# A change to a kernel

A Trainium2 kernel in raw Bass. Each change is traced through the code before it is run; then its result is given, and at the end why.

## The inputs

From the reference program:

~~~python
kernel_name = 'mk_gnn_resnorm_d1_gnn_r8_02b777'
_drawn_inputs = setup_inputs
def setup_inputs(seed: int=0):
    np.random.seed(seed)
    _w = jnp.asarray
    def _rec_inputs():
        import jax
        import jax.numpy as jnp
        _gk = jax.random.key(seed)
        x = -0.000202 + 1 * jax.random.normal(jax.random.fold_in(_gk, 1), (12500, 128), jnp.float32)
        src = jax.random.randint(jax.random.fold_in(_gk, 2), (400000,), 0, 12500, jnp.int32)
        dst = jnp.minimum((12500 * jax.random.uniform(jax.random.fold_in(_gk, 3), (400000,)) ** 2.0).astype(jnp.int32), 99999)
        _o = jnp.argsort(dst, stable=True)
        src = src[_o]
        dst = dst[_o]
        return (x, src, dst)
    x, src, dst = _rec_inputs()
    def _L0_gnn_setup():
        import jax, jax.numpy as jnp
        import numpy as np
        N_NODES = 6250
        N_EDGES = 100000
        D_MODEL = 128
        N_HEAD = 8
        key = jax.random.key(seed)
        k1, k2, k3, k4, k5 = jax.random.split(key, 5)
        scale = 1.0 / np.sqrt(D_MODEL)
        return {'embeds': jax.random.normal(k1, (N_NODES, D_MODEL), dtype=jnp.float32), 'edge_index': jax.random.randint(k2, (2, N_EDGES), 0, N_NODES, dtype=jnp.int64), 'qTrans': jax.random.normal(k3, (D_MODEL, D_MODEL), dtype=jnp.float32) * scale, 'kTrans': jax.random.normal(k4, (D_MODEL, D_MODEL), dtype=jnp.float32) * scale, 'vTrans': jax.random.normal(k5, (D_MODEL, D_MODEL), dtype=jnp.float32) * scale, 'ln_scale': jnp.ones((D_MODEL,), dtype=jnp.float32), 'ln_bias': jnp.zeros((D_MODEL,), dtype=jnp.float32)}
    _L0_gnn_all = _L0_gnn_setup()
    _L0_gnn_in = {k: v for k, v in _L0_gnn_all.items() if k in ('qTrans', 'kTrans', 'vTrans', 'ln_scale', 'ln_bias')}
    del _L0_gnn_all
    return {'x': x, 'src': src, 'dst': dst, 'L0_gnn_qTrans': _L0_gnn_in['qTrans'], 'L0_gnn_kTrans': _L0_gnn_in['kTrans'], 'L0_gnn_vTrans': _L0_gnn_in['vTrans'], 'L0_gnn_ln_scale': _L0_gnn_in['ln_scale'], 'L0_gnn_ln_bias': _L0_gnn_in['ln_bias']}
def setup_inputs(seed=0):
    import zlib
    import numpy as np
    out = dict(_drawn_inputs(seed))
    spreads = {'L0_gnn_ln_scale': (1.0, 0.2), 'L0_gnn_ln_bias': (0.0, 0.1)}
    factors = {}
    for name, (base, spread) in spreads.items():
        noise = np.random.default_rng([zlib.crc32(name.encode()), seed]).standard_normal(out[name].shape)
        drawn = base * np.exp(spread * noise) if base else spread * noise
        out[name] = jnp.asarray(drawn.astype(out[name].dtype))
    for name, factor in factors.items():
        out[name] = (out[name] * factor).astype(out[name].dtype)
    return out
~~~

## The kernel

This version passes the check below. Parts that the changes do not touch are left out, as marked.

~~~python
import concourse.bass as bass
from concourse import mybir
from contextlib import ExitStack
P = 128
NODES, EDGES, D, H = 12500, 400000, 128, 8
HD = D // H
NB = -(-NODES // P)
TAIL = NODES - (NB - 1) * P
ROW = 4096
LOG_ROW, LOG_P = 12, 7
FULL_ROWS = EDGES // ROW
REST = EDGES - FULL_ROWS * ROW
SENT_ROW = FULL_ROWS + 1
BPR = 4
PAIR = 2 * P
SENT_COLS = BPR * PAIR
PADB = BPR * (P - SENT_ROW)
assert PADB >= NB and P * ROW >= EDGES
LOC_SHIFT, BLK_SHIFT = 14, 22
KEY_BASE = 1 << 29
SENT_BIT = P << LOC_SHIFT
NO_BLOCK = P - 1
G = 4
PAIRS = -(-EDGES // PAIR) + NB
TILES = -(-2 * PAIRS // (4 * G)) * 4 * G
QUADS = TILES // G
ITERS = QUADS // 4
WD = D + H
KV = 2 * D
ORDER = [0, 4, 1, 5, 2, 6, 3, 7]
CH = 512
XC = 7
NCH = NB // XC
assert NCH * XC == NB
def flat(t, part_elems, off, dims):
    dims = [d for d in dims if d[1] > 1] or [[1, 1]]
    return bass.AP(t, off, [[part_elems, P]] + dims)
def bcast(v):
    return bass.AP(v.tensor, v.offset, [[0, P], [1, D]])
def build(nc, x, src, dst, wq, wk, wv, ln_scale, ln_bias, out):
    f32, bf16, i32 = mybir.dt.float32, mybir.dt.bfloat16, mybir.dt.int32
    ALU, ACT, AX = mybir.AluOpType, mybir.ActivationFunctionType, mybir.AxisListType
    ET = mybir.EngineType
    ctx = ExitStack()
    with ctx:
        def sb(name, shape, dt):
            return ctx.enter_context(nc.sbuf_tensor(name, shape, dt))
        def sem(name):
            return ctx.enter_context(nc.semaphore(name))
        kv_dram = nc.dram_tensor("kv_rows", [NB * P, KV], f32, kind="Internal").ap()
        q_nodes = sb("q_nodes", [P, NB * D], f32)
        acc = sb("acc", [P, NB * WD], f32)
        keys = sb("keys", [P, 2 * ROW], f32)
        blk_pack = sb("blk_pack", [1, QUADS], i32)
        kv = sb("kv", [P, 4, G, KV], f32)
        prod = sb("prod", [P, G * D], f32)
        wgt = sb("wgt", [P, 2, G, WD], f32)
        onehot = sb("onehot", [P, 4, G * P], bf16)
        onehot32 = sb("onehot32", [P, 2, G * P], f32)
# ... lines 60 to 70 left out
        key_const = sb("key_const", [P, 1], i32)
        sign_i = sb("sign_i", [P, LOG_P], i32)
        sign = sb("sign", [P, LOG_P], f32)
        blk_base = sb("blk_base", [P, 1], f32)
        last_step = sb("last_step", [P, 1], f32)
        small_i = sb("small_i", [P, 2], i32)
        src_in = acc[:, 0:ROW].bitcast(i32)
        dst_in = acc[:, ROW:2 * ROW].bitcast(i32)
# ... lines 79 to 88 left out
        cnt_i = prod[:, P:2 * P].bitcast(i32)
        pad = onehot32[:, 1, 2 * P:2 * P + PADB]
        padsel = onehotT[:, :, :].rearrange("p a b -> p (a b)")[:, 0:BPR * PADB].rearrange("p (i b) -> p i b", i=BPR)
        cut = att[:, 0, 0:BPR]
        cut_raw = att[:, 0, BPR:2 * BPR]
        kv_flat = kv[:, :, :, :].rearrange("p a b c -> p (a b c)")
        blk_row = kv_flat[0:1, 0:TILES].bitcast(i32)
        s_col = kv_flat[:, 2 * XC * D:2 * XC * D + SENT_COLS]
        s_val = kv_flat[:, 2 * XC * D + SENT_COLS:2 * XC * D + 2 * SENT_COLS]
        s_step = onehot32[:, :, :].rearrange("p a b -> p (a b)")
        assert 2 * XC * D + 2 * SENT_COLS <= 4 * G * KV and SENT_COLS <= 2 * G * P
        psum = ctx.enter_context(nc.psum_tensor("psum", [P, 8 * CH], f32))
        def bank(n):
            return psum[:, n * CH:(n + 1) * CH]
        consts = sem("consts")
        const_v = sem("const_v")
# ... lines 105 to 109 left out
        chain_v = sem("dve_step")
        chain_p = sem("pool_step")
        counted, totals = sem("counted"), sem("totals")
        cuts_ready, sents_ready, sents_in = sem("cuts_ready"), sem("sents_ready"), sem("sents_in")
        sort11 = sem("rows_before_sentinels")
        xt_psum, xt_sb, proj, qkv_sb, q_stored = (sem(n) for n in ("xt_psum", "xt_sb", "projected", "kv_in_sbuf", "q_in_sbuf"))
        kv_out = [sem("kv_stored_0"), sem("kv_stored_1")]
        c_sorted, c_flipped, c_moved = sem("chunk_sorted"), sem("chunk_flipped"), sem("chunk_moved")
# ... lines 118 to 121 left out
        att_done, w_done, acc_done = sem("att_clipped"), sem("weighted"), sem("accumulated")
# ... lines 123 to 129 left out
        block = ctx.enter_context(nc.Block())
        def side(buf):
            return buf * ROW
        NTR = 2 * LOG_P + 1
        def plan():
            steps = [("rows", k, j) for k in range(1, LOG_ROW) for j in range(k - 1, -1, -1)]
            steps.append(("sentinels", 0, 0))
            steps += [("rows", LOG_ROW, j) for j in range(LOG_ROW - 1, -1, -1)]
            n = 0
            for k in range(LOG_ROW + 1, LOG_ROW + LOG_P + 1):
                steps.append(("flip", n, k))
                steps += [("cols", k, j) for j in range(k - 1, LOG_ROW - 1, -1)]
                steps.append(("flip", n + 1, k))
                least = LOG_P + 1 if k == LOG_ROW + LOG_P else 0
                steps += [("rows", k, j) for j in range(LOG_ROW - 1, least - 1, -1)]
                n += 2
            steps.append(("flip", n, 0))
            return steps
        PLAN = plan()
        def buffers():
            at, found = 0, []
            for kind, _, _ in PLAN:
                found.append(at)
                if kind != "sentinels":
                    at = 1 - at
            return found + [at]
        BUF = buffers()
        FLIPS = [(s, PLAN[s][1], PLAN[s][2]) for s in range(len(PLAN)) if PLAN[s][0] == "flip"]
        assert len(FLIPS) == NTR
        SENT_BUF = BUF[PLAN.index(("sentinels", 0, 0))]
        END = BUF[-1]
        IDX = 1 - END
        tiles_i = keys[:, side(END):side(END) + TILES].bitcast(i32)
        idx_i = keys[:, side(IDX):side(IDX) + TILES].bitcast(i32)
        def quad_columns(q):
            both = keys[:, :].bitcast(i32).rearrange("p (two c) -> p two c", two=2)
            return both[:, :, bass.ds(q * G, G)]
        FIRST_IS_IDX = IDX == 0
        R_IDX, R_LOC = (0, 1) if FIRST_IS_IDX else (1, 0)
        def seg(j, pair):
            return bank(4 + 2 * (j % 2) + pair)[:, 0:WD]
        CLAMPED = "each packed block is the minimum of itself and NB - 1, taken on the chip"
        def packed_blocks(engine, first_quad, n):
            return nc.values_load_multi_w_load_instructions(blk_pack[0:1, bass.ds(first_quad, n)], engines=(engine,),
                                                            min_val=0, max_val=(1 << 2 * LOG_P) - 1,
                                                            skip_runtime_bounds_check_because=CLAMPED)[1]
        def block_of(packed, pair):
            field = (packed >> LOG_P) if pair else packed & (P - 1)
            return nc.s_assert_within(field, 0, NB - 1, skip_runtime_bounds_check_because=CLAMPED)
        FIN = NCH
        SLOT = ROW // 2
        def res(u):
            return keys[:, u * SLOT:u * SLOT + XC * D].rearrange("p (b d) -> p b d", b=XC)
        def res_b(u):
            return keys[:, u * SLOT + XC * D:u * SLOT + 2 * XC * D].rearrange("p (b d) -> p b d", b=XC)
        STAT = 21
        assert 2 * XC * D + XC * STAT <= SLOT
        def stat(u):
            return keys[:, u * SLOT + 2 * XC * D:u * SLOT + 2 * XC * D + XC * STAT].rearrange("p (b s) -> p b s", b=XC)
# ... lines 189 to 192 left out
        def _(sp):
# ... lines 194 to 205 left out
            def load_x(c, nblocks, into, slot, done):
                rows = x[bass.ds(c * XC * P, nblocks * P), :]
                sp.dma_start(into[:, slot, 0:nblocks, :], rows.rearrange("(b p) d -> p b d", p=P)).then_inc(done, 16)
            load_x(0, XC, xs, 0, x_in[0])
            load_x(1, XC, xs, 1, x_in[1])
            def prep(i, last, before_last):
                for u in range(2 * XC):
                    b = i * (2 * XC) + u
                    sp.wait_ge(qkv_sb, b + 1)
                    sp.dma_start(kv_dram[bass.ds(b * P, P), :], kv_out_buf[:, u % 2, :]).then_inc(kv_out[u % 2], 16)
                    if u % XC == XC - 1 and not last:
                        c = 2 * i + (2 if u < XC else 3)
                        sp.wait_ge(xt_psum, b + 1)
                        n = XC - 1 if before_last and u >= XC else XC
                        load_x(c, n, xs, u // XC, x_in[u // XC])
            sp.wait_ge(sents_ready, 1)
            sp.wait_ge(sort11, 1)
            sp.dma_start(keys[SENT_ROW:P, side(SENT_BUF):side(SENT_BUF) + SENT_COLS],
                         s_val[SENT_ROW:P, :]).then_inc(sents_in, 16)
            with sp.Fori(0, NCH // 2 - 2) as i:
                prep(i, False, False)
            prep(NCH // 2 - 2, False, True)
            prep(NCH // 2 - 1, True, False)
            sp.wait_ge(w_done, QUADS)
            sp.dma_start(scale_bc, bcast(ln_scale)).then_inc(sc_in, 16)
            sp.dma_start(bias_bc, bcast(ln_bias)).then_inc(sc_in, 16)
            def load_again(c, u, full, old):
                if old:
                    sp.wait_ge(res2, c - 3)
                rows = XC if full else XC - 1
                load_x(c, rows, xs4, u, xf_in[u])
# ... lines 237 to 258 left out
        def _(pool):
            steps = [0]
            def link(ins):
                steps[0] += 1
                ins.then_inc(chain_p, 1)
                pool.wait_ge(chain_p, steps[0])
            pool.memset(src_in[96:P, :], NO_BLOCK * P).then_inc(fill, 1)
            pool.wait_ge(fill, 1)
            pool.memset(dst_in[96:P, :], SENT_BIT).then_inc(fill, 1)
            pool.wait_ge(fill, 2)
            pool.memset(x_tail[:, :], 0.0).then_inc(consts, 1)
# ... lines 270 to 275 left out
            link(pool.affine_select(out=ident[:, :], in_=ident[:, :], compare_op=ALU.not_equal, fill=1.0, base=0,
                                    pattern=[[-1, P]], channel_multiplier=1))
            link(pool.tensor_copy(ident16[:, :], ident[:, :]))
            link(pool.iota(cnt_i[:, 0:P], [[1, P]], base=0, channel_multiplier=0))
            link(pool.tensor_copy(iota16[:, :], cnt_i[:, 0:P]))
            link(pool.iota(cnt_i[:, 0:NB + 1], [[-P, NB + 1]], base=0, channel_multiplier=0))
            link(pool.tensor_copy(thr, cnt_i[:, 0:NB + 1]))
# ... lines 283 to 291 left out
            link(pool.tensor_copy(blk_base[:, :], small_i[:, 0:1]))
            pool.tensor_copy(last_step[:, :], small_i[:, 1:2]).then_inc(consts, 1)
            pool.wait_ge(consts, 3)
            def settle():
                pool.sem_inc(settled_p, 1)
            pool.wait_ge(cuts_ready, 1)
            lo = 96
            col, val = s_col[lo:P, :], s_val[lo:P, :]
            link(pool.iota(col.bitcast(i32), [[1, SENT_COLS]], base=0, channel_multiplier=0))
            link(pool.tensor_copy(val, col.bitcast(i32)))
            link(pool.tensor_copy(col, val))
            link(pool.tensor_scalar(val, col, cut[lo:P, 0:1], blk_base[lo:P, :], ALU.is_ge, ALU.add))
            link(pool.tensor_scalar(s_step[lo:P, :], col, cut[lo:P, 1:2], None, ALU.is_ge))
            link(pool.tensor_tensor(val, val, s_step[lo:P, :], ALU.add))
            link(pool.tensor_scalar(s_step[lo:P, :], col, cut[lo:P, 2:3], None, ALU.is_ge))
            link(pool.tensor_tensor(val, val, s_step[lo:P, :], ALU.add))
            link(pool.tensor_scalar(s_step[lo:P, :], col, cut[lo:P, 3:4], last_step[lo:P, :], ALU.is_ge, ALU.mult))
            link(pool.tensor_tensor(val, val, s_step[lo:P, :], ALU.add))
            link(pool.tensor_scalar(col.bitcast(i32), val, float(1 << BLK_SHIFT), float(KEY_BASE + SENT_BIT), ALU.mult, ALU.add))
            pool.tensor_scalar(val, col, sign[lo:P, 0:1], None, ALU.mult).then_inc(sents_ready, 1)
            pool.wait_ge(sents_ready, 1)
            pool.memset(acc[:, :], 0.0).then_inc(acc_zero, 1)
            pool.wait_ge(acc_zero, 1)
            base = steps[0]
            for s in range(2):
                pool.wait_ge(kv_out[s], 16 * (NB // 2))
            def gather(i, first):
                for j in range(4):
                    q = i * 4 + j
# ... lines 321 to 332 left out
            def bc(v, n=XC):
                return v.unsqueeze(1).to_broadcast([P, n, D])
# ... lines 335 to 352 left out
            def count(t):
                act.activation(junk[:, 0:E2], src_cnt, ACT.Sign, bias=thr[:, bass.ds(t, 1)], scale=1.0,
                               accum_out=cnt[:, bass.ds(t, 1)]).then_inc(counted, 1)
                act.wait_ge(counted, t)
# ... lines 357 to 423 left out
            def steps(i, first, last):
                for j in range(4):
                    s = i * 4 + j
                    if not last:
                        copy_ring(s + 4, j, i * (16 * G) + 16 * G)
                    expand(s, j, first and j < 2)
                    if not (last and j == 3):
                        exps(s + 1, j + 1, first and j == 0)
                    if not (last and j >= 1):
                        move_T(s + 3, j + 3, False)
# ... lines 434 to 437 left out
            def root(u, o, var, std, c):
                act.wait_ge(var, c + 1)
                act.activation(stat(u)[:, :, o + 2], stat(u)[:, :, o + 1], ACT.Sqrt).then_inc(std, 1)
# ... lines 441 to 466 left out
        def _(pe):
# ... lines 468 to 507 left out
            def transposes(q, j, first2):
# ... lines 509 to 511 left out
                for t in range(G):
                    ins = pe.transpose(bank(j % 2)[:, t * P // 2:(t + 1) * P // 2].bitcast(bf16),
                                       onehot[:, j % 4, t * P:(t + 1) * P], ident16[:, :])
                ins.then_inc(t_ready, 1)
            def gather_q(q, j, packed, first2):
                pe.wait_ge(ohT_ready, q + 1)
                if not first2:
                    pe.wait_ge(att_done, q - 1)
                for t in range(G):
                    if t % 2 == 0:
                        at = block_of(packed, t // 2) * D
                    ins = pe.matmul(bank(2 + j % 2)[:, t * D:(t + 1) * D], onehotT[:, j % 2, t * P:(t + 1) * P],
                                    q_nodes[:, bass.ds(at, D)], start=True, stop=True)
                ins.then_inc(q_ready, 1)
            def segment_sum(q, j, first2):
                pe.wait_ge(w_done, q + 1)
                pe.wait_ge(oh32_ready, q + 1)
                if not first2:
                    pe.wait_ge(acc_done, (q - 1) * 2)
                for t in range(G):
                    ins = pe.matmul(seg(j, t // 2), onehot32[:, j % 2, t * P:(t + 1) * P], wgt[:, j % 2, t, :],
                                    start=(t % 2 == 0), stop=(t % 2 == 1))
                ins.then_inc(seg_ready, 1)
            early = packed_blocks(ET.PE, 0, 2)
            for q in range(3):
                transposes(q, q, q < 2)
                if q < 2:
                    gather_q(q, q, early[q], True)
            def steps(i, first, last):
                later = packed_blocks(ET.PE, i * 4 + 2, 2 if last else 4)
                for j in range(4):
                    s = i * 4 + j
                    if not (last and j >= 2):
                        gather_q(s + 2, j + 2, later[j], False)
                    if not (last and j >= 1):
                        transposes(s + 3, j + 3, False)
                    if not (first and j == 0):
                        segment_sum(s - 1, j + 3, first and j <= 2)
# ... lines 550 to 555 left out
        def _(dve):
            steps_v = [0]
            def link(ins):
                steps_v[0] += 1
                ins.then_inc(chain_v, 1)
                dve.wait_ge(chain_v, steps_v[0])
            dve.wait_ge(chain_p, 1)
            for m in range(LOG_P):
                link(dve.tensor_scalar(sign_i[:, m:m + 1], part_no[:, :], m, 1, ALU.logical_shift_right, ALU.bitwise_and))
            link(dve.tensor_scalar(sign[:, :], sign_i[:, :], -2.0, 1.0, ALU.mult, ALU.add))
            link(dve.tensor_scalar(key_const[:, :], part_no[:, :], 31, KEY_BASE, ALU.logical_shift_left, ALU.bitwise_or))
            first = keys[:, side(BUF[0]):side(BUF[0]) + ROW].bitcast(i32)
            other = keys[:, side(1 - BUF[0]):side(1 - BUF[0]) + ROW].bitcast(i32)
            dve.wait_ge(src_in_s, 48)
            link(dve.tensor_scalar(first, src_in, (P - 1) << LOG_P, BLK_SHIFT - LOG_P, ALU.bitwise_and, ALU.logical_shift_left))
            link(dve.tensor_scalar(other, src_in, P - 1, LOC_SHIFT, ALU.bitwise_and, ALU.logical_shift_left))
            link(dve.tensor_tensor(first, first, other, ALU.bitwise_or))
            dve.wait_ge(dst_in_s, 48)
            link(dve.tensor_tensor(other, first, dst_in, ALU.bitwise_or))
            link(dve.tensor_scalar(first, other, key_const[:, 0:1], None, ALU.bitwise_or))
            def exchange(to, at, k, j, negated=False, c=None, width=CH):
                o = 0 if c is None else c * width
                n = ROW if c is None else width
                if k is None:
                    dims = mins = maxs = [[2 << j, n >> (j + 1)], [1, 1 << j]]
                else:
                    rest = [[2 << j, 1 << (k - 1 - j)], [1, 1 << j]]
                    hi = [2 << k, n >> (k + 1)]
                    dims = [hi, [1 << k, 2]] + rest
                    mins = [hi, [(1 << k) + (1 << j), 2]] + rest
                    maxs = [hi, [(1 << k) - (1 << j), 2]] + rest
                if k is not None and n >> (k + 1) > 1 and k - 1 - j > 0 and j > 0:
                    for r, first_op, second_op in ((0, ALU.min, ALU.max), (1 << k, ALU.max, ALU.min)):
                        own = [hi] + rest
                        a, b = (flat(keys, 2 * ROW, at + o + r + h, own) for h in (0, 1 << j))
                        dve.tensor_tensor(flat(keys, 2 * ROW, to + o + r, own), a, b, first_op)
                        ins = dve.tensor_tensor(flat(keys, 2 * ROW, to + o + r + (1 << j), own), a, b, second_op)
                    return ins
                a = flat(keys, 2 * ROW, at + o, dims)
                b = flat(keys, 2 * ROW, at + o + (1 << j), dims)
                low = flat(keys, 2 * ROW, to + o, mins)
                high = flat(keys, 2 * ROW, to + o + (1 << j), maxs)
                if negated:
                    runs = [(0, ALU.min, ALU.max)] if k is None else [(0, ALU.min, ALU.max), (1 << k, ALU.max, ALU.min)]
                    for r, first_op, second_op in runs:
                        ab = [[2 << j, n >> (j + 1)] if k is None else [2 << k, n >> (k + 1)], [1, 1 << j]]
                        lo_at, lo_to = at + o + r, to + o + r
                        a, b = (flat(keys, 2 * ROW, lo_at + h, ab) for h in (0, 1 << j))
                        dve.scalar_tensor_tensor(flat(keys, 2 * ROW, lo_to, ab), b, -1.0, a, ALU.mult, first_op)
                        ins = dve.scalar_tensor_tensor(flat(keys, 2 * ROW, lo_to + (1 << j), ab), b, -1.0, a, ALU.mult, second_op)
                    return ins
                dve.tensor_tensor(low, a, b, ALU.min)
                return dve.tensor_tensor(high, a, b, ALU.max)
            def exchange_halves(to, at, c):
                a, b = (keys[:, at + h + c * CH:at + h + (c + 1) * CH] for h in (0, ROW // 2))
                dve.tensor_tensor(keys[:, to + c * CH:to + (c + 1) * CH], a, b, ALU.min)
                return dve.tensor_tensor(keys[:, to + ROW // 2 + c * CH:to + ROW // 2 + (c + 1) * CH], a, b, ALU.max)
            def cut_rows():
                dve.wait_ge(totals, 1)
                dve.wait_ge(consts, 3)
                tot = padsel.rearrange("p i b -> p (i b)")[:, 0:NB + 1]
                link(dve.tensor_copy(tot, bank(4)[:, 0:NB + 1]))
                link(dve.tensor_tensor(cnt_f[:, 0:NB], tot[:, 0:NB], tot[:, 1:NB + 1], ALU.subtract))
                link(dve.tensor_scalar(cnt_i[:, 0:NB], cnt_f[:, 0:NB], 0.5, None, ALU.mult))
                link(dve.tensor_scalar(cnt_i[:, 0:NB], cnt_i[:, 0:NB], PAIR - 1, None, ALU.bitwise_and))
                link(dve.tensor_scalar(cnt_i[:, 0:NB], cnt_i[:, 0:NB], -1.0, float(PAIR), ALU.mult, ALU.add))
                link(dve.tensor_scalar(cnt_i[:, 0:NB], cnt_i[:, 0:NB], PAIR - 1, None, ALU.bitwise_and))
                link(dve.tensor_copy(pad[:, 0:NB], cnt_i[:, 0:NB]))
                link(dve.tensor_tensor(padsel, mask, pad.unsqueeze(1).to_broadcast([P, BPR, PADB]), ALU.mult))
                link(dve.tensor_reduce(cut_raw, padsel, AX.X, ALU.add))
                link(dve.tensor_copy(cut[:, 0:1], cut_raw[:, 0:1]))
                for i in range(1, BPR):
                    ins = dve.tensor_tensor(cut[:, i:i + 1], cut[:, i - 1:i], cut_raw[:, i:i + 1], ALU.add)
                    if i < BPR - 1:
                        link(ins)
                ins.then_inc(cuts_ready, 1)
            for s, (kind, k, j) in enumerate(PLAN):
                at, to = side(BUF[s]), side(BUF[s + 1])
                if kind == "sentinels":
                    dve.nop().then_inc(sort11, 1)
                    dve.wait_ge(sents_in, 16)
                    continue
                if kind == "flip":
                    continue
                direction = k if kind == "rows" and k < LOG_ROW else None
# ... lines 641 to 650 left out
                elif chunked_in or chunked_out:
                    for pos, c in enumerate(ORDER):
# ... lines 653 to 655 left out
                        if chunked_out:
                            ins.then_inc(c_sorted, 1)
                    if not chunked_out:
                        link(ins)
                else:
                    link(exchange(to, at, direction, jj))
                if (k, j) == (LOG_ROW - 1, 6):
                    cut_rows()
            dve.wait_ge(c_moved, 8 * NTR)
            link(dve.tensor_scalar(blk_row[:, :], tiles_i[0:1, :], BLK_SHIFT, P - 1, ALU.logical_shift_right, ALU.bitwise_and))
            link(dve.tensor_scalar(blk_row[:, :], blk_row[:, :], float(NB - 1), None, ALU.min))
            by_quad = blk_row[:, :].rearrange("p (q g) -> p g q", g=G)
            link(dve.tensor_scalar(blk_pack[:, :], by_quad[:, 2, :], LOG_P, None, ALU.logical_shift_left))
            link(dve.tensor_tensor(blk_pack[:, :], blk_pack[:, :], by_quad[:, 0, :], ALU.bitwise_or))
            link(dve.tensor_scalar(idx_i, tiles_i, (1 << LOC_SHIFT) - 1, None, ALU.bitwise_and))
            dve.tensor_scalar(tiles_i, tiles_i, LOC_SHIFT, 2 * P - 1, ALU.logical_shift_right, ALU.bitwise_and).then_inc(decoded, 1)
            dve.wait_ge(decoded, 1)
            dve.wait_ge(acc_zero, 1)
            base_v = steps_v[0]
            def onehots(q, j, first):
                dve.wait_ge(ring_ready, q + 1)
                if not first:
                    dve.wait_ge(t_ready, q - 3)
                    dve.wait_ge(oh32_ready, q - 3)
                oh = onehot[:, j % 4, :].rearrange("p (g n) -> p g n", g=G)
                dve.tensor_tensor(oh, iota16[:, :].unsqueeze(1).to_broadcast([P, G, P]),
                                  ring[:, j % 4, R_LOC, :].unsqueeze(2).to_broadcast([P, G, P]), ALU.is_equal
                                  ).then_inc(oh_ready, 1)
            def products(q, j, arrived):
                dve.wait_ge(gathered[j % 4], arrived)
                dve.wait_ge(q_ready, q + 1)
                p = prod[:, :].rearrange("p (g d) -> p g d", g=G)
                ps = bank(2 + j % 2).rearrange("p (g d) -> p g d", g=G)
                dve.tensor_tensor(p, kv[:, j % 4, :, 0:D], ps, ALU.mult).then_inc(chain_v, 1)
            def reduce_heads(q, j):
                dve.wait_ge(chain_v, base_v + 2 * q + 1)
                dve.tensor_reduce(att[:, j % 2, :], prod[:, :].rearrange("p (gh e) -> p gh e", e=HD), AX.X, ALU.add
                                  ).then_inc(chain_v, 1)
            def clip(q, j):
                dve.wait_ge(chain_v, base_v + 2 * q + 2)
                dve.tensor_scalar(att[:, j % 2, :], att[:, j % 2, :], -10.0, 10.0, ALU.max, ALU.min).then_inc(att_done, 1)
            def weight(q, j, first2):
                dve.wait_ge(exp_ready, q + 1)
                w = wgt[:, j % 2, :, 0:D].rearrange("p g (h e) -> p g h e", h=H)
                v = kv[:, j % 4, :, D:KV].rearrange("p g (h e) -> p g h e", h=H)
                e = wgt[:, j % 2, :, D:WD].unsqueeze(3).to_broadcast([P, G, H, HD])
                dve.tensor_tensor(w, v, e, ALU.mult).then_inc(w_done, 1)
            def accumulate(q, j, t, packed, first):
                if t == 0:
                    dve.wait_ge(seg_ready, q + 1)
                if not (first and t == 0):
                    dve.wait_ge(acc_done, q * 2 + t)
                a = acc[:, bass.ds(block_of(packed, t) * WD, WD)]
                dve.tensor_tensor(a, a, seg(j, t), ALU.add).then_inc(acc_done, 1)
            for q in range(3):
                onehots(q, q, True)
# ... lines 712 to 714 left out
            def steps(i, first, last):
                for j in range(4):
                    s = i * 4 + j
                    old = not (first and j < 2)
                    new = not (last and j == 3)
                    if not (first and j == 0):
                        weight(s - 1, j + 3, False)
                    if not (last and j >= 1):
                        onehots(s + 3, j + 3, first and j == 0)
                    if new:
                        products(s + 1, j + 1, (i + (j + 1) // 4) * 64 + 64)
                    if j == 0:
                        packed = packed_blocks(ET.DVE, 0, 2) if first else packed_blocks(ET.DVE, i * 4 - 2, 4)
                    def add(t):
                        if old:
                            accumulate(s - 2, j + 2, t, packed[j - 2 if first else j], first and j == 2)
                    add(0)
                    if new:
                        reduce_heads(s + 1, j + 1)
                    add(1)
                    if new:
                        clip(s + 1, j + 1)
            steps(0, True, False)
            with dve.Fori(1, ITERS - 1) as i:
                steps(i, False, False)
            steps(ITERS - 1, False, True)
            weight(QUADS - 1, 3, False)
            packed = packed_blocks(ET.DVE, QUADS - 2, 2)
            for n in range(2):
                for t in range(2):
                    accumulate(QUADS - 2 + n, n, t, packed[n], False)
            dve.wait_ge(acc_done, QUADS * 2)
            STEPS_1, STEPS_2 = 7, 3
            def stats(a, u, o, eps, chain, at, done):
                for b in range(XC):
                    ins = dve.bn_stats(stat(u)[:, b, o - 6:o], a[:, b, :])
                ins.then_inc(chain, 1)
                dve.wait_ge(chain, at + 1)
                dve.sem_inc(settled_v, 1)
                for b in range(XC):
                    ins = dve.bn_aggr(stat(u)[:, b, o:o + 2], stat(u)[:, b, o - 6:o])
                ins.then_inc(chain, 1)
                dve.wait_ge(chain, at + 2)
                dve.tensor_scalar(stat(u)[:, :, o + 1], stat(u)[:, :, o + 1], eps, None, ALU.add).then_inc(done, 1)
            def coefs(u, o, std, coef, chain, at, c):
                dve.wait_ge(std, c + 1)
                dve.reciprocal(stat(u)[:, :, o + 3], stat(u)[:, :, o + 2]).then_inc(chain, 1)
# ... lines 762 to 782 left out
            def second(c, u):
                dve.wait_ge(res2, c + 1)
                stats(res_b(u), u, 16, 1e-5, chain_2, c * STEPS_2, var2)
# ... lines 786 to 803 left out
_INS = ["x", "src", "dst", "L0_gnn_qTrans", "L0_gnn_kTrans", "L0_gnn_vTrans", "L0_gnn_ln_scale", "L0_gnn_ln_bias"]
POOL_CONSTS = 10
def kernel(**inputs):
# ... lines 807 to 812 left out
    for name in _INS:
        a = _np.ascontiguousarray(inputs[name])
        arrays[f"in_{name}"] = a
        args.append(nc.dram_tensor(f"in_{name}", a.shape, _mybir.dt.from_np(a.dtype), kind="ExternalInput").ap())
    args.append(nc.dram_tensor("out_0", (NODES, D), _mybir.dt.float32, kind="ExternalOutput").ap())
# ... lines 818 to 821 left out
~~~

## The check

Each version is built for the chip and then run in the instruction-level simulator with its race detector on. The run must end, and the outputs must be finite and agree with the reference within bounds. A version can fail by a data race, a semaphore race, a deadlock, NaN or inf, wrong values, a read of memory that it has not written, or a refusal by the build. The simulator fills memory that was never written with NaN and refuses most reads of bytes that still belong to an earlier tile. The race detector takes semaphore waits and drains, with what follows from them, as order. Queue order serves between TensorE's matmuls and transposes, except in the row-tile case below; on another engine it does not order a compute instruction's write after an earlier compute instruction's read, whatever the distance. It also counts as data races, when nothing orders them, two engines on one PSUM bank and 32-partition quadrant, reads included; two matmuls from different row tiles of one tiling mode into one bank and quadrant; and two Pool instructions in which different Q7 cores both read or both write the same 16 partitions, the cores being counted from each operand's start partition. A wait on an engine's compute instruction covers its earlier compute instructions. Most reads of SBUF or PSUM bytes last written under another tensor's name are refused, padding included.

## Change 1, to the kernel above

~~~diff
--- before.py
+++ after.py
@@ -12,17 +12,16 @@
 REST = EDGES - FULL_ROWS * ROW
 SENT_ROW = FULL_ROWS + 1
 BPR = 4
-PAIR = 2 * P
-SENT_COLS = BPR * PAIR
+SENT_COLS = BPR * P
 PADB = BPR * (P - SENT_ROW)
 assert PADB >= NB and P * ROW >= EDGES
 LOC_SHIFT, BLK_SHIFT = 14, 22
 KEY_BASE = 1 << 29
-SENT_BIT = P << LOC_SHIFT
+SENT_BIT = 1 << LOC_SHIFT
 NO_BLOCK = P - 1
 G = 4
-PAIRS = -(-EDGES // PAIR) + NB
-TILES = -(-2 * PAIRS // (4 * G)) * 4 * G
+FULL = (EDGES + NB * (P - 1)) // P
+TILES = -(-FULL // (4 * G)) * 4 * G
 QUADS = TILES // G
 ITERS = QUADS // 4
 WD = D + H
@@ -32,9 +31,9 @@
 XC = 7
 NCH = NB // XC
 assert NCH * XC == NB
-def flat(t, part_elems, off, dims):
+def flat(t, part_elems, off, dims, rows=P):
     dims = [d for d in dims if d[1] > 1] or [[1, 1]]
-    return bass.AP(t, off, [[part_elems, P]] + dims)
+    return bass.AP(t, off, [[part_elems, rows]] + dims)
 def bcast(v):
     return bass.AP(v.tensor, v.offset, [[0, P], [1, D]])
 def build(nc, x, src, dst, wq, wk, wv, ln_scale, ln_bias, out):
@@ -93,10 +92,10 @@
         cut_raw = att[:, 0, BPR:2 * BPR]
         kv_flat = kv[:, :, :, :].rearrange("p a b c -> p (a b c)")
         blk_row = kv_flat[0:1, 0:TILES].bitcast(i32)
-        s_col = kv_flat[:, 2 * XC * D:2 * XC * D + SENT_COLS]
-        s_val = kv_flat[:, 2 * XC * D + SENT_COLS:2 * XC * D + 2 * SENT_COLS]
+        s_rank = kv_flat[:, 2 * XC * D:2 * XC * D + 2 * SENT_COLS]
+        s_val = kv_flat[:, 2 * XC * D + 2 * SENT_COLS:2 * XC * D + 4 * SENT_COLS]
         s_step = onehot32[:, :, :].rearrange("p a b -> p (a b)")
-        assert 2 * XC * D + 2 * SENT_COLS <= 4 * G * KV and SENT_COLS <= 2 * G * P
+        assert 2 * XC * D + 4 * SENT_COLS <= 4 * G * KV and 2 * SENT_COLS <= 2 * G * P
         psum = ctx.enter_context(nc.psum_tensor("psum", [P, 8 * CH], f32))
         def bank(n):
             return psum[:, n * CH:(n + 1) * CH]
@@ -111,7 +110,7 @@
         chain_p = sem("pool_step")
         counted, totals = sem("counted"), sem("totals")
         cuts_ready, sents_ready, sents_in = sem("cuts_ready"), sem("sents_ready"), sem("sents_in")
-        sort11 = sem("rows_before_sentinels")
+        sents_free = sem("sentinels_place_free")
         xt_psum, xt_sb, proj, qkv_sb, q_stored = (sem(n) for n in ("xt_psum", "xt_sb", "projected", "kv_in_sbuf", "q_in_sbuf"))
         kv_out = [sem("kv_stored_0"), sem("kv_stored_1")]
         c_sorted, c_flipped, c_moved = sem("chunk_sorted"), sem("chunk_flipped"), sem("chunk_moved")
@@ -132,15 +131,13 @@
             return buf * ROW
         NTR = 2 * LOG_P + 1
         def plan():
-            steps = [("rows", k, j) for k in range(1, LOG_ROW) for j in range(k - 1, -1, -1)]
-            steps.append(("sentinels", 0, 0))
-            steps += [("rows", LOG_ROW, j) for j in range(LOG_ROW - 1, -1, -1)]
+            steps = [("rows", k, j) for k in range(1, LOG_ROW + 1) for j in range(k - 1, -1, -1)]
             n = 0
             for k in range(LOG_ROW + 1, LOG_ROW + LOG_P + 1):
                 steps.append(("flip", n, k))
                 steps += [("cols", k, j) for j in range(k - 1, LOG_ROW - 1, -1)]
                 steps.append(("flip", n + 1, k))
-                least = LOG_P + 1 if k == LOG_ROW + LOG_P else 0
+                least = LOG_P if k == LOG_ROW + LOG_P else 0
                 steps += [("rows", k, j) for j in range(LOG_ROW - 1, least - 1, -1)]
                 n += 2
             steps.append(("flip", n, 0))
@@ -150,13 +147,14 @@
             at, found = 0, []
             for kind, _, _ in PLAN:
                 found.append(at)
-                if kind != "sentinels":
-                    at = 1 - at
+                at = 1 - at
             return found + [at]
         BUF = buffers()
         FLIPS = [(s, PLAN[s][1], PLAN[s][2]) for s in range(len(PLAN)) if PLAN[s][0] == "flip"]
         assert len(FLIPS) == NTR
-        SENT_BUF = BUF[PLAN.index(("sentinels", 0, 0))]
+        CUTS_AT = PLAN.index(("rows", LOG_ROW, 10))
+        SENTS_AT = PLAN.index(("rows", LOG_ROW, 2))
+        SENT_BUF = BUF[SENTS_AT + 1]
         END = BUF[-1]
         IDX = 1 - END
         tiles_i = keys[:, side(END):side(END) + TILES].bitcast(i32)
@@ -166,16 +164,17 @@
             return both[:, :, bass.ds(q * G, G)]
         FIRST_IS_IDX = IDX == 0
         R_IDX, R_LOC = (0, 1) if FIRST_IS_IDX else (1, 0)
-        def seg(j, pair):
-            return bank(4 + 2 * (j % 2) + pair)[:, 0:WD]
+        def seg(j, t):
+            return bank(4 + 2 * (j % 2) + t // 2)[:, (t % 2) * WD:(t % 2 + 1) * WD]
         CLAMPED = "each packed block is the minimum of itself and NB - 1, taken on the chip"
         def packed_blocks(engine, first_quad, n):
             return nc.values_load_multi_w_load_instructions(blk_pack[0:1, bass.ds(first_quad, n)], engines=(engine,),
-                                                            min_val=0, max_val=(1 << 2 * LOG_P) - 1,
+                                                            min_val=0, max_val=(1 << G * LOG_P) - 1,
                                                             skip_runtime_bounds_check_because=CLAMPED)[1]
-        def block_of(packed, pair):
-            field = (packed >> LOG_P) if pair else packed & (P - 1)
-            return nc.s_assert_within(field, 0, NB - 1, skip_runtime_bounds_check_because=CLAMPED)
+        def places(packed, width):
+            fields = [(packed >> (LOG_P * t)) & (P - 1) if t < G - 1 else packed >> (LOG_P * t) for t in range(G)]
+            return [nc.snap(nc.s_assert_within(f, 0, NB - 1, skip_runtime_bounds_check_because=CLAMPED) * width)
+                    for f in fields]
         FIN = NCH
         SLOT = ROW // 2
         def res(u):
@@ -219,9 +218,10 @@
                         n = XC - 1 if before_last and u >= XC else XC
                         load_x(c, n, xs, u // XC, x_in[u // XC])
             sp.wait_ge(sents_ready, 1)
-            sp.wait_ge(sort11, 1)
-            sp.dma_start(keys[SENT_ROW:P, side(SENT_BUF):side(SENT_BUF) + SENT_COLS],
-                         s_val[SENT_ROW:P, :]).then_inc(sents_in, 16)
+            sp.wait_ge(sents_free, 1)
+            ends = keys[SENT_ROW:P, side(SENT_BUF):side(SENT_BUF) + ROW]
+            sp.dma_start(ends[:, 0:SENT_COLS], s_val[SENT_ROW:P, 0:SENT_COLS]).then_inc(sents_in, 16)
+            sp.dma_start(ends[:, ROW - SENT_COLS:ROW], s_val[SENT_ROW:P, SENT_COLS:2 * SENT_COLS]).then_inc(sents_in, 16)
             with sp.Fori(0, NCH // 2 - 2) as i:
                 prep(i, False, False)
             prep(NCH // 2 - 2, False, True)
@@ -276,7 +276,7 @@
             link(pool.affine_select(out=ident[:, :], in_=ident[:, :], compare_op=ALU.not_equal, fill=1.0, base=0,
                                     pattern=[[-1, P]], channel_multiplier=1))
             link(pool.tensor_copy(ident16[:, :], ident[:, :]))
-            link(pool.iota(cnt_i[:, 0:P], [[1, P]], base=0, channel_multiplier=0))
+            link(pool.iota(cnt_i[:, 0:P], [[2, P]], base=0, channel_multiplier=0))
             link(pool.tensor_copy(iota16[:, :], cnt_i[:, 0:P]))
             link(pool.iota(cnt_i[:, 0:NB + 1], [[-P, NB + 1]], base=0, channel_multiplier=0))
             link(pool.tensor_copy(thr, cnt_i[:, 0:NB + 1]))
@@ -294,21 +294,28 @@
             pool.wait_ge(consts, 3)
             def settle():
                 pool.sem_inc(settled_p, 1)
+            lo = 96
+            rank, val = s_rank[lo:P, :], s_val[lo:P, :]
+            left, right = (s_val[lo:P, h * SENT_COLS:(h + 1) * SENT_COLS] for h in range(2))
+            link(pool.iota(left.bitcast(i32), [[1, SENT_COLS]], base=SENT_COLS, channel_multiplier=0))
+            link(pool.iota(right.bitcast(i32), [[-1, SENT_COLS]], base=2 * SENT_COLS - 1, channel_multiplier=0))
+            link(pool.tensor_copy(rank, val.bitcast(i32)))
+            pool.wait_ge(const_v, 1)
+            for h in range(2):
+                side_sign = sign[lo:P, 0:1]
+                half = s_rank[lo:P, h * SENT_COLS:(h + 1) * SENT_COLS]
+                link(pool.tensor_scalar(s_step[lo:P, 0:1], side_sign, float(-SENT_COLS if h == 0 else SENT_COLS), None, ALU.mult))
+                link(pool.tensor_scalar(half, half, s_step[lo:P, 0:1], None, ALU.add))
             pool.wait_ge(cuts_ready, 1)
-            lo = 96
-            col, val = s_col[lo:P, :], s_val[lo:P, :]
-            link(pool.iota(col.bitcast(i32), [[1, SENT_COLS]], base=0, channel_multiplier=0))
-            link(pool.tensor_copy(val, col.bitcast(i32)))
-            link(pool.tensor_copy(col, val))
-            link(pool.tensor_scalar(val, col, cut[lo:P, 0:1], blk_base[lo:P, :], ALU.is_ge, ALU.add))
-            link(pool.tensor_scalar(s_step[lo:P, :], col, cut[lo:P, 1:2], None, ALU.is_ge))
+            link(pool.tensor_scalar(val, rank, cut[lo:P, 0:1], blk_base[lo:P, :], ALU.is_ge, ALU.add))
+            link(pool.tensor_scalar(s_step[lo:P, :], rank, cut[lo:P, 1:2], None, ALU.is_ge))
             link(pool.tensor_tensor(val, val, s_step[lo:P, :], ALU.add))
-            link(pool.tensor_scalar(s_step[lo:P, :], col, cut[lo:P, 2:3], None, ALU.is_ge))
+            link(pool.tensor_scalar(s_step[lo:P, :], rank, cut[lo:P, 2:3], None, ALU.is_ge))
             link(pool.tensor_tensor(val, val, s_step[lo:P, :], ALU.add))
-            link(pool.tensor_scalar(s_step[lo:P, :], col, cut[lo:P, 3:4], last_step[lo:P, :], ALU.is_ge, ALU.mult))
+            link(pool.tensor_scalar(s_step[lo:P, :], rank, cut[lo:P, 3:4], last_step[lo:P, :], ALU.is_ge, ALU.mult))
             link(pool.tensor_tensor(val, val, s_step[lo:P, :], ALU.add))
-            link(pool.tensor_scalar(col.bitcast(i32), val, float(1 << BLK_SHIFT), float(KEY_BASE + SENT_BIT), ALU.mult, ALU.add))
-            pool.tensor_scalar(val, col, sign[lo:P, 0:1], None, ALU.mult).then_inc(sents_ready, 1)
+            link(pool.tensor_scalar(rank.bitcast(i32), val, float(1 << BLK_SHIFT), float(KEY_BASE + SENT_BIT), ALU.mult, ALU.add))
+            pool.tensor_scalar(val, rank, sign[lo:P, 0:1], None, ALU.mult).then_inc(sents_ready, 1)
             pool.wait_ge(sents_ready, 1)
             pool.memset(acc[:, :], 0.0).then_inc(acc_zero, 1)
             pool.wait_ge(acc_zero, 1)
@@ -514,23 +521,21 @@
                                        onehot[:, j % 4, t * P:(t + 1) * P], ident16[:, :])
                 ins.then_inc(t_ready, 1)
             def gather_q(q, j, packed, first2):
+                at = places(packed, D)
                 pe.wait_ge(ohT_ready, q + 1)
                 if not first2:
                     pe.wait_ge(att_done, q - 1)
                 for t in range(G):
-                    if t % 2 == 0:
-                        at = block_of(packed, t // 2) * D
                     ins = pe.matmul(bank(2 + j % 2)[:, t * D:(t + 1) * D], onehotT[:, j % 2, t * P:(t + 1) * P],
-                                    q_nodes[:, bass.ds(at, D)], start=True, stop=True)
+                                    q_nodes[:, bass.ds(at[t], D)], start=True, stop=True)
                 ins.then_inc(q_ready, 1)
             def segment_sum(q, j, first2):
                 pe.wait_ge(w_done, q + 1)
                 pe.wait_ge(oh32_ready, q + 1)
                 if not first2:
-                    pe.wait_ge(acc_done, (q - 1) * 2)
+                    pe.wait_ge(acc_done, (q - 1) * G)
                 for t in range(G):
-                    ins = pe.matmul(seg(j, t // 2), onehot32[:, j % 2, t * P:(t + 1) * P], wgt[:, j % 2, t, :],
-                                    start=(t % 2 == 0), stop=(t % 2 == 1))
+                    ins = pe.matmul(seg(j, t), onehot32[:, j % 2, t * P:(t + 1) * P], wgt[:, j % 2, t, :], start=True, stop=True)
                 ins.then_inc(seg_ready, 1)
             early = packed_blocks(ET.PE, 0, 2)
             for q in range(3):
@@ -562,20 +567,18 @@
             dve.wait_ge(chain_p, 1)
             for m in range(LOG_P):
                 link(dve.tensor_scalar(sign_i[:, m:m + 1], part_no[:, :], m, 1, ALU.logical_shift_right, ALU.bitwise_and))
-            link(dve.tensor_scalar(sign[:, :], sign_i[:, :], -2.0, 1.0, ALU.mult, ALU.add))
+            dve.tensor_scalar(sign[:, :], sign_i[:, :], -2.0, 1.0, ALU.mult, ALU.add).then_inc(const_v, 1)
+            dve.wait_ge(const_v, 1)
             link(dve.tensor_scalar(key_const[:, :], part_no[:, :], 31, KEY_BASE, ALU.logical_shift_left, ALU.bitwise_or))
             first = keys[:, side(BUF[0]):side(BUF[0]) + ROW].bitcast(i32)
             other = keys[:, side(1 - BUF[0]):side(1 - BUF[0]) + ROW].bitcast(i32)
             dve.wait_ge(src_in_s, 48)
-            link(dve.tensor_scalar(first, src_in, (P - 1) << LOG_P, BLK_SHIFT - LOG_P, ALU.bitwise_and, ALU.logical_shift_left))
-            link(dve.tensor_scalar(other, src_in, P - 1, LOC_SHIFT, ALU.bitwise_and, ALU.logical_shift_left))
-            link(dve.tensor_tensor(first, first, other, ALU.bitwise_or))
+            link(dve.tensor_scalar(other, src_in, LOC_SHIFT + 1, key_const[:, 0:1], ALU.logical_shift_left, ALU.bitwise_or))
             dve.wait_ge(dst_in_s, 48)
-            link(dve.tensor_tensor(other, first, dst_in, ALU.bitwise_or))
-            link(dve.tensor_scalar(first, other, key_const[:, 0:1], None, ALU.bitwise_or))
-            def exchange(to, at, k, j, negated=False, c=None, width=CH):
-                o = 0 if c is None else c * width
-                n = ROW if c is None else width
+            link(dve.tensor_tensor(first, other, dst_in, ALU.bitwise_or))
+            def exchange(to, at, k, j, negated=False, c=None, rows=P):
+                o = 0 if c is None else c * CH
+                n = ROW if c is None else CH
                 if k is None:
                     dims = mins = maxs = [[2 << j, n >> (j + 1)], [1, 1 << j]]
                 else:
@@ -587,14 +590,14 @@
                 if k is not None and n >> (k + 1) > 1 and k - 1 - j > 0 and j > 0:
                     for r, first_op, second_op in ((0, ALU.min, ALU.max), (1 << k, ALU.max, ALU.min)):
                         own = [hi] + rest
-                        a, b = (flat(keys, 2 * ROW, at + o + r + h, own) for h in (0, 1 << j))
-                        dve.tensor_tensor(flat(keys, 2 * ROW, to + o + r, own), a, b, first_op)
-                        ins = dve.tensor_tensor(flat(keys, 2 * ROW, to + o + r + (1 << j), own), a, b, second_op)
+                        a, b = (flat(keys, 2 * ROW, at + o + r + h, own, rows) for h in (0, 1 << j))
+                        dve.tensor_tensor(flat(keys, 2 * ROW, to + o + r, own, rows), a, b, first_op)
+                        ins = dve.tensor_tensor(flat(keys, 2 * ROW, to + o + r + (1 << j), own, rows), a, b, second_op)
                     return ins
-                a = flat(keys, 2 * ROW, at + o, dims)
-                b = flat(keys, 2 * ROW, at + o + (1 << j), dims)
-                low = flat(keys, 2 * ROW, to + o, mins)
-                high = flat(keys, 2 * ROW, to + o + (1 << j), maxs)
+                a = flat(keys, 2 * ROW, at + o, dims, rows)
+                b = flat(keys, 2 * ROW, at + o + (1 << j), dims, rows)
+                low = flat(keys, 2 * ROW, to + o, mins, rows)
+                high = flat(keys, 2 * ROW, to + o + (1 << j), maxs, rows)
                 if negated:
                     runs = [(0, ALU.min, ALU.max)] if k is None else [(0, ALU.min, ALU.max), (1 << k, ALU.max, ALU.min)]
                     for r, first_op, second_op in runs:
@@ -617,9 +620,9 @@
                 link(dve.tensor_copy(tot, bank(4)[:, 0:NB + 1]))
                 link(dve.tensor_tensor(cnt_f[:, 0:NB], tot[:, 0:NB], tot[:, 1:NB + 1], ALU.subtract))
                 link(dve.tensor_scalar(cnt_i[:, 0:NB], cnt_f[:, 0:NB], 0.5, None, ALU.mult))
-                link(dve.tensor_scalar(cnt_i[:, 0:NB], cnt_i[:, 0:NB], PAIR - 1, None, ALU.bitwise_and))
-                link(dve.tensor_scalar(cnt_i[:, 0:NB], cnt_i[:, 0:NB], -1.0, float(PAIR), ALU.mult, ALU.add))
-                link(dve.tensor_scalar(cnt_i[:, 0:NB], cnt_i[:, 0:NB], PAIR - 1, None, ALU.bitwise_and))
+                link(dve.tensor_scalar(cnt_i[:, 0:NB], cnt_i[:, 0:NB], P - 1, None, ALU.bitwise_and))
+                link(dve.tensor_scalar(cnt_i[:, 0:NB], cnt_i[:, 0:NB], -1.0, float(P), ALU.mult, ALU.add))
+                link(dve.tensor_scalar(cnt_i[:, 0:NB], cnt_i[:, 0:NB], P - 1, None, ALU.bitwise_and))
                 link(dve.tensor_copy(pad[:, 0:NB], cnt_i[:, 0:NB]))
                 link(dve.tensor_tensor(padsel, mask, pad.unsqueeze(1).to_broadcast([P, BPR, PADB]), ALU.mult))
                 link(dve.tensor_reduce(cut_raw, padsel, AX.X, ALU.add))
@@ -631,10 +634,6 @@
                 ins.then_inc(cuts_ready, 1)
             for s, (kind, k, j) in enumerate(PLAN):
                 at, to = side(BUF[s]), side(BUF[s + 1])
-                if kind == "sentinels":
-                    dve.nop().then_inc(sort11, 1)
-                    dve.wait_ge(sents_in, 16)
-                    continue
                 if kind == "flip":
                     continue
                 direction = k if kind == "rows" and k < LOG_ROW else None
@@ -657,16 +656,22 @@
                             ins.then_inc(c_sorted, 1)
                     if not chunked_out:
                         link(ins)
+                elif s == SENTS_AT:
+                    dve.nop().then_inc(sents_free, 1)
+                    link(exchange(to, at, direction, jj, rows=SENT_ROW))
+                    dve.wait_ge(sents_in, 32)
                 else:
                     link(exchange(to, at, direction, jj))
-                if (k, j) == (LOG_ROW - 1, 6):
+                if s == CUTS_AT:
                     cut_rows()
             dve.wait_ge(c_moved, 8 * NTR)
             link(dve.tensor_scalar(blk_row[:, :], tiles_i[0:1, :], BLK_SHIFT, P - 1, ALU.logical_shift_right, ALU.bitwise_and))
             link(dve.tensor_scalar(blk_row[:, :], blk_row[:, :], float(NB - 1), None, ALU.min))
             by_quad = blk_row[:, :].rearrange("p (q g) -> p g q", g=G)
-            link(dve.tensor_scalar(blk_pack[:, :], by_quad[:, 2, :], LOG_P, None, ALU.logical_shift_left))
-            link(dve.tensor_tensor(blk_pack[:, :], blk_pack[:, :], by_quad[:, 0, :], ALU.bitwise_or))
+            link(dve.tensor_copy(blk_pack[:, :], by_quad[:, 0, :]))
+            for t in range(1, G):
+                link(dve.tensor_scalar(by_quad[:, t, :], by_quad[:, t, :], LOG_P * t, None, ALU.logical_shift_left))
+                link(dve.tensor_tensor(blk_pack[:, :], blk_pack[:, :], by_quad[:, t, :], ALU.bitwise_or))
             link(dve.tensor_scalar(idx_i, tiles_i, (1 << LOC_SHIFT) - 1, None, ALU.bitwise_and))
             dve.tensor_scalar(tiles_i, tiles_i, LOC_SHIFT, 2 * P - 1, ALU.logical_shift_right, ALU.bitwise_and).then_inc(decoded, 1)
             dve.wait_ge(decoded, 1)
@@ -700,12 +705,12 @@
                 v = kv[:, j % 4, :, D:KV].rearrange("p g (h e) -> p g h e", h=H)
                 e = wgt[:, j % 2, :, D:WD].unsqueeze(3).to_broadcast([P, G, H, HD])
                 dve.tensor_tensor(w, v, e, ALU.mult).then_inc(w_done, 1)
-            def accumulate(q, j, t, packed, first):
+            def accumulate(q, j, t, at, first):
                 if t == 0:
                     dve.wait_ge(seg_ready, q + 1)
                 if not (first and t == 0):
-                    dve.wait_ge(acc_done, q * 2 + t)
-                a = acc[:, bass.ds(block_of(packed, t) * WD, WD)]
+                    dve.wait_ge(acc_done, q * G + t)
+                a = acc[:, bass.ds(at[t], WD)]
                 dve.tensor_tensor(a, a, seg(j, t), ALU.add).then_inc(acc_done, 1)
             for q in range(3):
                 onehots(q, q, True)
@@ -721,19 +726,23 @@
                         weight(s - 1, j + 3, False)
                     if not (last and j >= 1):
                         onehots(s + 3, j + 3, first and j == 0)
+                    if j == 0:
+                        packed = packed_blocks(ET.DVE, 0, 2) if first else packed_blocks(ET.DVE, i * 4 - 2, 4)
+                    if old:
+                        at = places(packed[j - 2 if first else j], WD)
                     if new:
                         products(s + 1, j + 1, (i + (j + 1) // 4) * 64 + 64)
-                    if j == 0:
-                        packed = packed_blocks(ET.DVE, 0, 2) if first else packed_blocks(ET.DVE, i * 4 - 2, 4)
                     def add(t):
                         if old:
-                            accumulate(s - 2, j + 2, t, packed[j - 2 if first else j], first and j == 2)
+                            accumulate(s - 2, j + 2, t, at, first and j == 2)
                     add(0)
                     if new:
                         reduce_heads(s + 1, j + 1)
                     add(1)
                     if new:
                         clip(s + 1, j + 1)
+                    add(2)
+                    add(3)
             steps(0, True, False)
             with dve.Fori(1, ITERS - 1) as i:
                 steps(i, False, False)
@@ -741,9 +750,10 @@
             weight(QUADS - 1, 3, False)
             packed = packed_blocks(ET.DVE, QUADS - 2, 2)
             for n in range(2):
-                for t in range(2):
-                    accumulate(QUADS - 2 + n, n, t, packed[n], False)
-            dve.wait_ge(acc_done, QUADS * 2)
+                at = places(packed[n], WD)
+                for t in range(G):
+                    accumulate(QUADS - 2 + n, n, t, at, False)
+            dve.wait_ge(acc_done, QUADS * G)
             STEPS_1, STEPS_2 = 7, 3
             def stats(a, u, o, eps, chain, at, done):
                 for b in range(XC):
~~~

### Trace

1. Hunks in order.
- Constants: SENT_COLS 1024 to 512, SENT_BIT 2^21 to 2^14, TILES and QUADS recomputed for padding to 128.
- `flat`/`exchange`: a `rows` argument, `width` dropped.
- `s_rank`/`s_val`: kv_flat views, each 1024 columns.
- `sort11` becomes `sents_free`; the plan loses "sentinels"; `least` goes 8 to 7; CUTS_AT and SENTS_AT are new, and SENT_BUF is redefined.
- `seg`: two column ranges in each of banks 4-7. `places`: four 7-bit fields.
- SP: two sentinel DMAs. Pool: iota16 step 2, ranks built before `cuts_ready`.
- PE: four block offsets, `acc_done` in units of G.
- DVE: `const_v`, new key build, mask 127, SENTS_AT branch, packing, four accumulates.

2. Sizes. NB=98, SENT_ROW=98. FULL=(400000+98*127)//128=3222, TILES=3232, QUADS=808, ITERS=202. Each block padded to a multiple of 128 gives at most 3222 tiles, and 3232 fits ROW=4096. Sentinels need at most 4*127=508 of 512 ranks per row. The kv assert gives 1792+2048=3840 <= 4096, and s_step needs 1024 <= 1024.

3. Key layout. `src_in << 15` puts the location in bits 15-21 and the block in 22-28; bit 14 is the sentinel and bits 0-13 the index (<12500). KEY_BASE is bit 29, parity bit 31. Does the mix of immediate 15 and pointer key_const hold? Both ops are bitwise, and the Trainium skill's page on DVE scalar operands says that raw-bit mode takes immediates and 4-byte pointers unconverted. key_const is finished by its `link`. 12499<<15 stays below 2^29.

4. Decoding. `>> 14 & 255` yields 2*loc+sent. iota16 holds 0,2,..,254, eight bits at most, so a bf16 value would be exact. A real key equals one entry; an odd sentinel equals none. Filler 127*128 with SENT_BIT decodes to 1 and index 0, harmless.

5. Ranks. left=512..1023, right=1023..512. Even row (sign +1): left minus 512 is 0..511, right plus 512 is 1535..1024. Odd row: left becomes 1024..1535, right 511..0. Anything above cut3 (<=508) becomes NO_BLOCK. Stored keys are negated on odd rows, so both kinds are ascending: fillers in the middle, pads at the proper end. Computed filler 127*2^22+2^29+2^14 spans 16 significant bits, exact in fp32 and equal to the original filler.

6. Do columns 512..3583 of rows 98-127 hold the filler in SENT_BUF, although the SENTS_AT exchange skips those rows? These rows were uniform from `first = other | dst_in` (real data ends in row 97), and every earlier exchange wrote the same value over all rows of both buffers. The destination therefore keeps identical fillers. Steps j=1,0 leave a sorted row unchanged.

7. Order around that DMA. Step (12,3) ends in `link`, so its reads of the destination buffer are complete before `dve.nop().then_inc(sents_free, 1)`. SP then writes rows 98-127 while DVE writes rows 0-97: disjoint. `dve.wait_ge(sents_in, 32)` asks for the full total of two 16-increment DMAs, so partial counts cannot satisfy it. The next read is covered.

8. Deadlock? Pool's `sents_ready` needs `const_v` 1, issued early by DVE, and `cuts_ready`, issued after (12,10). SP needs both it and `sents_free` at (12,2), later in DVE order. DVE waits on SP's sentinel DMAs only after `sents_free` is issued. No cycle.

9. Pool early writes. Each operand starts at partition 96 and each op is linked. `sign` is covered by `const_v`; `cut` by `cuts_ready`. s_rank, s_val and s_step column 0 are now written before `cuts_ready`. Could mask, junk or src_cnt live there? Their declarations are left out; printed `pad` is onehot32 columns 768-887, away from column 0. Any other increment of `const_v` is likewise not printed. This remains a risk, not a finding.

10. Plan. Distances down to 128 in the last merge isolate each group of 128, which is one tile. Step count goes from 197 moves (78+15+28+76) to 198, so END becomes 0 and IDX 1. tiles_i, idx_i, R_IDX and R_LOC derive from it. Chunked code is partly left out; a j=7 exchange fits a 512-column chunk.

11. Cuts. `(128 - (cnt & 127)) & 127` is the wanted pad. cut_rows moves to (12,10), still before SENTS_AT. bank(4) is read under `totals`; PE's next writers are left out.

12. Packing. Fields of 7 bits end at bit 27; shifts and ORs are raw, and the copy of field 0 is <=97. Each in-place shift is linked before its OR. `places` extracts t=3 with `>> 21`, no mask needed. `nc.snap` of an expression: the form on `nc` is not shown elsewhere, and register count cannot be formed.

13. PSUM. WD=136, two outputs occupy columns 0-271 of one bank. Does t=1 with start=True spoil t=0? The PSUM page of the Trainium skill says that first_mm clears bits and not data; each product is a complete group, so t=0 survives.

14. Bank reuse. segment_sum(q) waits `acc_done >= (q-1)*4`, meaning quads 0..q-2 are added; q-2 is the last user of these banks. q=2 waits 4: quad 0. q=807 waits 3224: quads 0..805. DVE waits `seg_ready` q+1 first, so PE and DVE never share a bank unordered.

15. Accumulates. For quad q, t waits q*4+t, exactly the number issued before; equal blocks within a quad are serial. Trip 0: quad 0 at j=2, t=0 without wait, t=1 waits 1. Middle s: accumulates quad s-2 with fields from i*4-2+j. The tail does 806 and 807, ending at 3232. PE step s needs accumulates through s-3, all done in DVE step s-1; no cycle. An `acc_done` wait in left-out lines would need scaling; none is printed.

16. PE loads: early 0,1; trip i loads 4i+2..4i+5; last loads 806,807. In bounds.

17. Forecast: a pass. The riskiest new access is the sentinel DMA beside the 98-row exchange, closed by the preceding `link` and `dve.wait_ge(sents_in, 32)`. What remains doubtful is the hidden aliases under Pool's earlier writes (a race) and the snapped registers (a refusal).

Verdict before the run: it passes the check (chance of passing: 75 in 100).

### Result

The version passed the check.

## Why change 1 passed

A near version failed with a data race:

~~~text
RaceCondition: Single-core race (core 0)
READ(sign) without proper synchronization with prior op WRITE(sign) which is DVE instruction #8, but this READ is only synchronized with DVE instructions through #0.
Prior Instruction I-4008 : DVE TensorScalarPtr wait:S[dve_step]>=7 out=[dt.float32@sign_set:[[7, 128], [1, 7]]] in=[dt.int32@sign_i_set:[[7, 128], [1, 7]], -2, 1] op0=AluOpType.mult reverse0=False op1=AluOpType.add reverse1=False apply_transpose=False is_tensor_scalar_addr=False is_scalar_tensor_tensor=False is_tensor_tensor_scan=False negate_second_output=False  update:S[dve_step]++1
[cut]
~~~

From that version to this one:

~~~diff
--- before.py
+++ after.py
@@ -301,4 +301,5 @@
             link(pool.iota(right.bitcast(i32), [[-1, SENT_COLS]], base=2 * SENT_COLS - 1, channel_multiplier=0))
             link(pool.tensor_copy(rank, val.bitcast(i32)))
+            pool.wait_ge(const_v, 1)
             for h in range(2):
                 side_sign = sign[lo:P, 0:1]
@@ -567,5 +568,6 @@
             for m in range(LOG_P):
                 link(dve.tensor_scalar(sign_i[:, m:m + 1], part_no[:, :], m, 1, ALU.logical_shift_right, ALU.bitwise_and))
-            link(dve.tensor_scalar(sign[:, :], sign_i[:, :], -2.0, 1.0, ALU.mult, ALU.add))
+            dve.tensor_scalar(sign[:, :], sign_i[:, :], -2.0, 1.0, ALU.mult, ALU.add).then_inc(const_v, 1)
+            dve.wait_ge(const_v, 1)
             link(dve.tensor_scalar(key_const[:, :], part_no[:, :], 31, KEY_BASE, ALU.logical_shift_left, ALU.bitwise_or))
             first = keys[:, side(BUF[0]):side(BUF[0]) + ROW].bitcast(i32)
~~~

The easiest place to break is Pool's early read of `sign`. The change moves rank building ahead of `pool.wait_ge(cuts_ready, 1)`. In the kernel before it, Pool read `sign` only after that wait, and `cuts_ready` is incremented by a DVE instruction far later than the write of `sign`. That order no longer covers `side_sign`.

The printed lines that restore it are `.then_inc(const_v, 1)` on the DVE write of `sign` and `pool.wait_ge(const_v, 1)` before the loop that reads it.

The near version has neither. It writes `sign` under `link`, whose `chain_v` wait is made by DVE alone. Its message says this: `READ(sign)` lacks order against `WRITE(sign)`, DVE instruction #8, the reader being synchronized only through #0. The reading instruction is cut off; it is likely the `s_step` scale that takes `side_sign`. The deciding rule, that a cross-engine read needs a wait reaching the write, comes from the message and the check.

The other risky access also holds: the sentinel DMAs write rows 98-127 while DVE writes rows 0-97. The `link` before `sents_free` closes the earlier reads, and `dve.wait_ge(sents_in, 32)` requires both DMAs in full.

The trace in hindsight. The forecast was right. Steps 8 and 9 decided the place where the near version fails: `const_v` is issued early by DVE, and "`sign` is covered by `const_v`". Steps 6 and 7 closed the sentinel DMAs; steps 14 and 15 closed the `acc_done` counts, 3224 for quad 807 and 3232 at the end. 

The last step ranked the DMA as the riskiest access; the `sign` read was the one a near version broke, and the trace had closed it. Steps 7, 9, 10, 11 and 15 rested partly on left-out lines. The result settles two open doubts for the check: no race from hidden aliases under Pool's earlier writes, and no refusal of the `nc.snap` values. Chip behaviour was not run.

To carry over. When a change moves work ahead of a cross-engine wait, list every operand that the old wait covered, small constants such as `sign` included, and find for each a wait on the reading engine that reaches its writer; a chain semaphore waited on only by the writing engine does not serve.
